# A change to a kernel

A Trainium2 kernel in raw Bass. Each change is traced through the code before it is run; then its result is given, and at the end why.

## The inputs

The reference program's inputs, by name, type and shape:

~~~text
x: float32 [128, 64, 512]
itok_B_1_198: int32 [128]
L0_cond_weights: float32 [200, 64, 64]
L0_ffn_W1: float32 [2048, 512]
L0_ffn_b1: float32 [2048]
L0_ffn_W2: float32 [512, 2048]
L0_ffn_b2: float32 [512]
~~~

## The kernel

This version passes the check below. Parts that the changes do not touch are left out, as marked.

~~~python
import concourse.bass as bass
from concourse import mybir
from concourse.alu_op_type import AluOpType as ALU
from contextlib import ExitStack
FP32 = mybir.dt.float32
FP16 = mybir.dt.float16
I32 = mybir.dt.int32
I16 = mybir.dt.int16
ACT = mybir.ActivationFunctionType
AX = mybir.AxisListType
RMAX = bass.bass_isa.ReduceOp.max
RADD = bass.bass_isa.ReduceOp.add
P = 128
def build(nc, x, cond, wcond, W1, b1, W2, b2, out):
    HALVES, _, C, _, T = x.shape
    B = cond.shape[0]
    S = wcond.shape[0]
    H = W2.shape[1] * P
    ROWS = B * C
    R = 512
    NB = ROWS // R
    RT = R // P
    KT = T // P
    HT = H // P
    WCH = 4
    HC = HT // WCH
    LOADS = 8
    THRESHOLD, QMAX, EPS = 0.05, 7.0, 1e-8
    TOP = float(2 ** 14)
    TINY = float(2.0 ** -100)
    TINY0 = float(2.0 ** -55)
    EXPONENT = 0x7F800000
    MAGIC = 1.5 * 2 ** 23
    HB = 4
    BB = R // C
    HALF = BB // 2
    DIRECT = 2
# ... lines 38 to 42 left out
    with ctx:
        def sb(name, shape, dt):
            return ctx.enter_context(nc.sbuf_tensor(name, shape, dt))
        def pb(name, shape, dt):
            return ctx.enter_context(nc.psum_tensor(name, shape, dt))
        def sem(name):
            return ctx.enter_context(nc.semaphore(name))
        NY = NB - 2
# ... lines 51 to 55 left out
        T2T = wts[:, KT * H:2 * KT * H].rearrange("p (j n) -> p j n", j=HT)
        hsp = wts[:, 2 * KT * H:].rearrange("p (a j r) -> p a j r", a=2, j=HT)
# ... lines 58 to 70 left out
        ALL = slice(0, 2)
        CUT = {0: [(slice(m, m + 1), slice(n, n + 1)) for m in (0, 1) for n in (0, 1)],
# ... lines 73 to 75 left out
        PIECES = [(b, m, n) for b in range(NB) for m, n in CUT.get(b, [(ALL, ALL)])]
        LAST_OF = {b: i for i, (b, _, _) in enumerate(PIECES)}
        BY_VECTOR = (0, 1, 3)
        def y_of(b):
            return y[:, b, :, :] if b < NY else (yx[:, :, :], psEnd[1])[b - NY]
        def y_piece(b, m, n):
            return (y_of(b) if b < NY else psEnd[b - NY]).rearrange("p (m n) t -> p m n t", m=2)[:, m, n, :]
        def q_piece(b, m, n):
            return y_piece(b, m, n).bitcast(I16).rearrange("p m n (t w) -> p m n t w", w=2)[:, :, :, :, 0]
        def x_piece(b, m, n):
            return xhalf[b][m.start] if b in xhalf else xtail[b][:, m, n, :]
        xd = yx[:, :, :]
        csp = yc[:, :, :].bitcast(FP16).rearrange("p r t -> p (r t)")\
            .rearrange("p (a k r) -> p a k r", a=2, k=KT)
        def f16(ap):
            return ap.bitcast(FP16).rearrange("p s r t -> p (s r t)")
        def flat(ap):
            return ap.rearrange("p s r t -> p (s r t)")
        w1s, w1abs, w2s = flat(y[:, 0:4, :, :]), flat(y[:, 4:8, :, :]), flat(y[:, 8:12, :, :])
        mask1, neg2, dump2 = f16(y[:, 12:14, :, :]), f16(y[:, 6:8, :, :]), f16(y[:, 0:4, :, :])
        t1_flat, t2_flat = wts[:, 0:KT * H], wts[:, KT * H:2 * KT * H]
        QUARTER = KT * H // WCH
# ... lines 98 to 103 left out
        cf1 = y[:, 4, :, :]
        dump_x = hsp[:, 0, 0:RT, :].rearrange("p j r -> p (j r)")
        def place(ap):
            return ap.rearrange("p (m n t) -> p m n t", m=2, n=2)
        t1_rows = t1_flat.bitcast(FP32).rearrange("p (w m n t) -> p w m n t", w=2, m=2, n=2)
# ... lines 109 to 119 left out
        APART = (7, 9, 10, 11, 12)
        XS = len(xtail)
# ... lines 122 to 124 left out
        def stat(n=1):
            s = [next(slots) for _ in range(n)]
            return st[:, s[0]:s[0] + n]
# ... lines 128 to 131 left out
        dl1, nd1, dl2, nd2 = stat(), stat(), stat(), stat()
# ... lines 133 to 136 left out
        xw, xwr, bxw, pxw, rxw, sxw = (stat(2) for _ in range(6))
# ... lines 138 to 146 left out
        psH = ps[:, 0:HB, :]
        psC = ps[:, HB:HB + 2, :].rearrange("p i (k r) -> p (i k) r", k=KT // 2)
        psY = ps[:, HB + 2:, :]
        psC0 = psY[:, :, :].rearrange("p i (k r) -> p (i k) r", k=KT // 2)
        psN1, psN2 = psH[:, HB - 1, :], ps[:, HB, 0:1]
        psY0 = [psY[:, 0, :], psY[:, 1, :], psH[:, 2, :], psH[:, 3, :]]
        def half_rows(half):
            return slice(half * HALF * C, (half + 1) * HALF * C)
        psEnd = [ps[:, 0:HB, :], ps[:, HB:, :]]
        cond_loaded, b1_loaded, b2_loaded = sem("cond_loaded"), sem("b1_loaded"), sem("b2_loaded")
        w1_loaded = [sem(f"w1_loaded{c}") for c in range(LOADS)]
        w2_loaded = [sem(f"w2_loaded{c}") for c in range(WCH)]
        w_gathered = [sem("w_gathered0"), sem("w_gathered1")]
        pool_waited = sem("pool_waited")
        consts_made, idx_made, ids_made = sem("consts_made"), sem("idx_made"), sem("ids_made")
        zero_made = sem("zero_made")
        diagonal_cleared, w_spread = sem("diagonal_cleared"), sem("w_spread")
        max1_part, max1_all = sem("max1_part"), sem("max1_all")
        xwb_part, xwb_all = sem("xwb_part"), sem("xwb_all")
        x0_summed = sem("x0_summed")
        mask1_made = sem("mask1_made")
        wd_gathered = [sem(f"wd_gathered{b}") for b in range(DIRECT)]
        c0_hi_made, c0_split = sem("c0_hi_made"), sem("c0_split")
        w1abs_made = sem("w1abs_made")
        relu_summed, relu2_summed = sem("relu_summed"), sem("relu2_summed")
        max2_part, max2_all = sem("max2_part"), sem("max2_all")
        sum1_part, sum1_all = sem("sum1_part"), sem("sum1_all")
        sum2_part, sum2_all = sem("sum2_part"), sem("sum2_all")
        delta1_ready, delta2_ready = sem("delta1_ready"), sem("delta2_ready")
        t1_made, t2_made = sem("t1_made"), sem("t2_made")
        n1_counted, n2_counted = sem("n1_counted"), sem("n2_counted")
        n_read, n2_read = sem("n_read"), sem("n2_read")
        xd_loaded, xdirect_loaded = sem("xd_loaded"), [sem(f"xdirect_loaded{b}") for b in range(DIRECT)]
        xw_part, xw_all, xscale_ready = sem("xw_part"), sem("xw_all"), sem("xscale_ready")
        xhi_made, x_split = sem("xhi_made"), sem("x_split")
        c_made, c_copied = sem("c_made"), sem("c_copied")
        cmax_part, cmax_all = sem("cmax_part"), sem("cmax_all")
        cscale_ready, hscale_ready = sem("cscale_ready"), sem("hscale_ready")
        chi_made, c_split = sem("chi_made"), sem("c_split")
        h_summed, g_made, hhi_made, h_split = sem("h_summed"), sem("g_made"), sem("hhi_made"), sem("h_split")
        quarters_used = sem("quarters_used")
        y_moved = sem("y_moved")
        y_summed, y_stored, y_maxed = sem("y_summed"), sem("y_stored"), sem("y_maxed")
        dve_step = sem("dve_step")
        ymax_part, ymax_all, q_ready = sem("ymax_part"), sem("ymax_all"), sem("q_ready")
        xt_loaded = [sem(f"xt_loaded{b}") for b in range(NB)]
        xt_half_loaded = {b: [sem(f"xt_half_loaded{b}_{m}") for m in (0, 1)] for b in xhalf}
        eighth_used = sem("eighth_used")
        q_rounded_vector, q_rounded, o_made = sem("q_rounded_vector"), sem("q_rounded"), sem("o_made")
# ... lines 196 to 198 left out
        def _(sp):
            def load_direct(b):
                sp.dma_start(xdirect[b].rearrange("p (m n) t -> p m n t", m=2), x_v[:, 2 * b:2 * b + 2, :, :]).then_inc(xdirect_loaded[b], 16)
            def load_half(n, half_block):
                for a in range(2):
                    sp.dma_start(xd[a * C:(a + 1) * C, :, :].rearrange("p (s n) t -> p s (n t)", s=2),
                                 x_cgs[:, bass.ds(half_block, 1), :, :].rearrange("c g s t -> c (g s) t"))\
                        .then_inc(xd_loaded, 16)
            def load_weight(to, source, pieces, loaded):
                size = KT * H // pieces
                for c in range(pieces):
                    part = slice(c * size, (c + 1) * size)
                    sp.dma_start(to[:, part], source[:, part]).then_inc(loaded[c], 16)
            load_weight(w1s, W1.rearrange("p c k h -> p (c k h)"), LOADS, w1_loaded)
            load_direct(0)
# ... lines 214 to 219 left out
            def transfers(b, m, n):
                cut = [slice(i, i + 1) for i in range(m.start, m.stop)] if b in APART else [m]
                return [(slice(2 * b + c.start, 2 * b + c.stop), x_piece(b, c, n), n) for c in cut]
            def rows_of(view, halves, n):
                return view[:, halves, n, :]
            def load_tail(b):
                for rows, to, n in transfers(b, ALL, ALL):
                    sp.dma_start(to, rows_of(x_v, rows, n)).then_inc(xt_loaded[b], 16)
            def load_half_tail(b, h):
                m = slice(h, h + 1)
                sp.dma_start(x_piece(b, m, ALL), rows_of(x_v, slice(2 * b + h, 2 * b + h + 1), ALL))\
                    .then_inc(xt_half_loaded[b][h], 16)
            sp.wait_ge(c_made, 2 * NB)
            for b in range(2):
                load_tail(b)
            sp.wait_ge(h_summed, NB * HT - HT // 2)
            load_tail(2)
            sp.wait_ge(h_summed, NB * HT)
            for b in range(3, 5):
                load_tail(b)
            sp.wait_ge(y_moved, 1)
            sp.wait_ge(y_maxed, (NB - 1) * RT)
            load_tail(5)
            sp.wait_ge(h_split, NB * HT)
            load_tail(6)
            sp.wait_ge(quarters_used, 1)
# ... lines 246 to 253 left out
            load_half_tail(11, 1)
            sp.wait_ge(y_summed, NB * RT)
            load_half_tail(12, 0)
            load_half_tail(12, 1)
# ... lines 258 to 267 left out
        def _(pool):
            def gather(b, columns):
                nc.gpsimd.tensor_copy(ids[:, :], columns).then_inc(ids_made, 1)
                pool.wait_ge(ids_made, b - DIRECT + 1)
                pool.sem_inc(pool_waited, 1)
                for j in range(BB):
                    nc.gpsimd.indirect_dma_start(
                        out=wg[:, j, :], out_offset=None, in_=w_rows[:, :],
                        in_offset=bass.IndirectOffsetOnAxis(ap=ids[:, j:j + 1], axis=0)).then_inc(w_gathered[j // HALF], 16)
            def gather_direct(b, tiles):
                for r in tiles:
                    nc.gpsimd.indirect_dma_start(
                        out=wg[:, b * RT + r, :], out_offset=None, in_=w_rows[:, :],
                        in_offset=bass.IndirectOffsetOnAxis(ap=idsd[:, b, r:r + 1], axis=0)).then_inc(wd_gathered[b], 16)
            pool.wait_ge(idx_made, 1)
            gather_direct(0, range(RT))
            gather_direct(1, range(0, 2))
            def all_max(part, count, out_ap, in_ap, all_sem):
                pool.wait_ge(part, count)
                pool.sem_inc(pool_waited, 1)
                nc.gpsimd.partition_all_reduce(out_ap, in_ap, P, RMAX).then_inc(all_sem, 1)
            def all_max_c(b):
                all_max(cmax_part, b, mr, ms, cmax_all)
            all_max(max1_part, 1, m1r, m1, max1_all)
            gather_direct(1, range(2, RT))
            pool.wait_ge(x0_summed, 1)
            all_max(xwb_part, 1, xwbr, xwb, xwb_all)
            pool.wait_ge(sum1_part, 1)
            nc.gpsimd.partition_all_reduce(rs1r, rs1s, P, RADD).then_inc(sum1_all, 1)
            pool.wait_ge(w_spread, DIRECT)
            gather(DIRECT, idx[:, DIRECT * BB:(DIRECT + 1) * BB])
            all_max(max2_part, 1, mx2r, mx2, max2_all)
            all_max_c(1)
            pool.wait_ge(sum2_part, 1)
            nc.gpsimd.partition_all_reduce(sum2r, sum2, P, RADD).then_inc(sum2_all, 1)
            all_max(xw_part, 1, xwr, xw, xw_all)
            all_max(xw_part, 2, xwr, xw, xw_all)
            def block_step(i, columns):
                all_max_c(i + 1)
                gather(i + 2, columns)
                for h in range(2):
                    all_max(xw_part, 2 * i + 1 + h, xwr, xw, xw_all)
            with pool.Fori(1, NB - 2) as i:
                pool.wait_ge(x_split, 2 * i)
                block_step(i, idx[:, bass.ds((i + 2) * BB, BB)])
            all_max_c(NB - 1)
            pool.wait_ge(ymax_part, 1)
            nc.gpsimd.partition_all_reduce(ymr, ym, P, RMAX).then_inc(ymax_all, 1)
        @block.tensor
        def _(pe):
            def condition(b, half):
                pe.wait_ge(x_split, 2 * (b - DIRECT) + half + 1)
                pe.wait_ge(c_copied, 2 * (b - 1) + half)
                for k in range(KT):
                    tk = slice(k * P, (k + 1) * P)
                    for j in range(HALF):
                        n = half * HALF + j
                        at = half * HALF + j % 2 * 2 + j // 2
                        for a in range(2):
                            last = nc.tensor.matmul(psC[:, k, j * C:(j + 1) * C], xs[:, at, tk], ws[:, a, n, :],
                                                    start=(a == 0), stop=(a == 1))
                last.then_inc(c_made, 1)
            def condition_direct(b, half, bank):
                for k in range(KT):
                    for j in range(RT // 2):
                        r = half * RT // 2 + j
                        last = nc.tensor.matmul(bank[:, k, j * P:(j + 1) * P], xdirect[b][:, r, k * P:(k + 1) * P],
                                                wdirect[:, r, :], start=True, stop=True)
                last.then_inc(c_made, 1)
            def first(b, j, wait_bank=True, wait_c=True):
                if wait_bank:
                    pe.wait_ge(g_made, HT * b + j - HB + 1)
                for k in range(KT):
                    if wait_c and j == 0 and k % (KT // 2) == 0:
                        pe.wait_ge(c_split, 2 * (b - 1) + k // (KT // 2) + 1)
                    for a in range(2):
                        last = nc.tensor.matmul(psH[:, j % HB, :], T1T[:, j // HC, k, j % HC * P:(j % HC + 1) * P],
                                                csp[:, a, k, :], start=(k == 0 and a == 0), stop=(k == KT - 1 and a == 1))
                last.then_inc(h_summed, 1)
            def second(b, r):
                pe.wait_ge(y_stored, RT * b + r - 1)
                for j in range(HT):
                    if r == 0:
                        pe.wait_ge(h_split, HT * b + j + 1)
                    for a in range(2):
                        last = nc.tensor.matmul(psY[:, r % 2, :], hsp[:, a, j, r * P:(r + 1) * P], T2T[:, j, :],
                                                start=(j == 0 and a == 0), stop=(j == HT - 1 and a == 1))
                last.then_inc(y_summed, 1)
            def quarter(ap, c, n):
                return ap[:, c * QUARTER + n * T:c * QUARTER + (n + 1) * T]
            def count1(c):
                pe.wait_ge(mask1_made, c + 1)
                for n in range(WCH):
                    last = nc.tensor.matmul(psN1, twos[:, :], quarter(mask1, c, n), start=(c == 0 and n == 0),
                                            stop=(c == WCH - 1 and n == WCH - 1))
                if c == WCH - 1:
                    last.then_inc(n1_counted, 1)
            def count2(c):
                for n in range(QUARTER // P):
                    at = c * QUARTER + n * P
                    last = nc.tensor.matmul(psN2, neg2[:, at:at + P], twos[:, 0:1], start=(c == 0 and n == 0),
                                            stop=(c == WCH - 1 and n == QUARTER // P - 1))
                if c == WCH - 1:
                    last.then_inc(n2_counted, 1)
            pe.wait_ge(consts_made, 1)
            pe.wait_ge(xdirect_loaded[0], 16)
            pe.wait_ge(w_spread, 1)
            condition_direct(0, 0, psC)
            condition_direct(0, 1, psC0)
            for c in range(WCH):
                count1(c)
            pe.wait_ge(c0_split, 2)
            for j in range(HT):
                pe.wait_ge(t1_made, j // HC + 1)
                if j == HB - 1:
                    pe.wait_ge(n_read, 1)
                first(0, j, wait_bank=j >= HB, wait_c=False)
                if j == 0:
                    pe.wait_ge(xdirect_loaded[1], 16)
                    pe.wait_ge(w_spread, 2)
                    condition_direct(1, 0, psC)
                    condition_direct(1, 1, psC0)
            pe.wait_ge(c_copied, 2)
            pe.wait_ge(g_made, HT)
            for j in range(HT):
                if j % HC == 0:
                    pe.wait_ge(t2_made, j // HC + 1)
                if j == 3 * HC:
                    for c in range(WCH):
                        count2(c)
                pe.wait_ge(h_split, j + 1)
                for r in range(RT):
                    for a in range(2):
                        last = nc.tensor.matmul(psY0[r], hsp[:, a, j, r * P:(r + 1) * P], T2T[:, j, :],
                                                start=(j == 0 and a == 0), stop=(j == HT - 1 and a == 1))
                    if j == HT - 1:
                        last.then_inc(y_summed, 1)
            for j in range(HT):
                if j in (2, 3):
                    pe.wait_ge(y_stored, j + 1)
                first(1, j)
            pe.wait_ge(n2_read, 1)
            def block_step(i):
                condition(i + 1, 0)
                second(i, 0)
                condition(i + 1, 1)
                second(i, 1)
                for r in range(2, RT):
                    second(i, r)
                for j in range(HT):
                    first(i + 1, j)
            with pe.Fori(1, NB - 1) as i:
                block_step(i)
            def last_second(r, j, last):
                for a in range(2):
                    ins = nc.tensor.matmul(psEnd[1][:, r, :], hsp[:, a, j, r * P:(r + 1) * P], T2T[:, j, :],
                                           start=(j == 0 and a == 0), stop=(last and a == 1))
                return ins
            pe.wait_ge(y_stored, RT * (NB - 1))
            pe.wait_ge(c_copied, 2 * (NB - 1))
            for j in range(3 * HT // 4):
                pe.wait_ge(h_split, HT * (NB - 1) + j + 1)
                for r in range(RT):
                    ins = last_second(r, j, False)
                if j % (HT // 4) == HT // 4 - 1:
                    ins.then_inc(quarters_used, 1)
            LATE = HT - 2
            def finish(r, from_j):
                for j in range(from_j, HT):
                    if r == 0:
                        pe.wait_ge(h_split, HT * (NB - 1) + j + 1)
                    ins = last_second(r, j, j == HT - 1)
                ins.then_inc(y_summed, 1)
            finish(0, 3 * HT // 4)
            finish(1, 3 * HT // 4)
# ... lines 443 to 449 left out
        def _(act):
            act.dma_start(condb[:, :], cond.rearrange("(a b) -> a b", a=1).to_broadcast([P, B])).then_inc(cond_loaded, 16)
            act.dma_start(b1t[:, :], b1).then_inc(b1_loaded, 16)
            def copy_c(b, half):
                act.wait_ge(c_made, 2 * b + half + 1)
                nc.scalar.activation(cf[:, :, half_rows(half)], psC[:, :, :], ACT.Copy, scale=cinv[:, half:half + 1]).then_inc(c_copied, 1)
            def copy_c_direct(b, half, bank):
                act.wait_ge(c_made, 2 * b + half + 1)
                nc.scalar.activation(cf1[:, :, half_rows(half)], bank, ACT.Copy).then_inc(c_copied, 1)
            def high_c0(half, bank):
                act.wait_ge(cscale_ready, 1)
                act.wait_ge(c_made, half + 1)
                nc.scalar.activation(csp[:, 0, :, half_rows(half)], bank, ACT.Copy, scale=s_c).then_inc(c0_hi_made, 1)
            def spread_w(b):
                act.wait_ge(wd_gathered[b], 16 * RT)
                nc.scalar.activation(wdirect[0:C, :, 0:C], wg[0:C, b * RT:(b + 1) * RT, :], ACT.Copy)
                nc.scalar.activation(wdirect[C:P, :, C:P], wg[C:P, b * RT:(b + 1) * RT, :], ACT.Copy).then_inc(w_spread, 1)
            def high_x(n, half):
                act.wait_ge(xscale_ready, n + 1)
                js = slice(half * HALF, (half + 1) * HALF)
                nc.scalar.activation(xs[:, js, :], xd, ACT.Copy, scale=sxw[:, 0:1])
                nc.scalar.activation(ws[:, 0, js, :], wg[:, js, :], ACT.Copy, scale=sxw[:, 1:2]).then_inc(xhi_made, 1)
            def high_c(b, cf=cf):
                act.wait_ge(cscale_ready, b + 1)
                act.wait_ge(c_copied, 2 * b)
                for k in (slice(0, KT // 2), slice(KT // 2, KT)):
                    nc.scalar.activation(csp[:, 0, k, :], cf[:, k, :], ACT.Copy, scale=s_c).then_inc(chi_made, 1)
            def gelu(b, j, wait_slot=True):
                act.wait_ge(h_summed, HT * b + j + 1)
                if wait_slot:
                    act.wait_ge(h_split, HT * b + j - HB + 1)
                nc.scalar.activation(g[:, j % HB, :], psH[:, j % HB, :], ACT.Gelu, bias=b1t[:, j:j + 1],
                                     scale=ascale).then_inc(g_made, 1)
            def high_h(b, j):
                act.wait_ge(g_made, HT * b + j + 1)
                nc.scalar.activation(hsp[:, 0, j, :], g[:, j % HB, :], ACT.Copy, scale=s_h).then_inc(hhi_made, 1)
            def hidden(b, beside, wait_c=True):
                act.wait_ge(hscale_ready, b + 1)
                if wait_c:
                    act.wait_ge(c_split, 2 * b)
                for j in range(HT):
                    gelu(b, j, wait_slot=j >= HB)
                    if j:
                        high_h(b, j - 1)
                    beside(j)
                high_h(b, HT - 1)
            act.wait_ge(zero_made, 1)
            nc.scalar.activation(first_gelu, zero, ACT.Gelu)
            def absolute(c):
                act.wait_ge(w1_loaded[c], 16)
                part = slice(c * QUARTER // 2, (c + 1) * QUARTER // 2)
                nc.scalar.activation(w1abs[:, part], w1s[:, part], ACT.Abs).then_inc(w1abs_made, 1)
            def relu1(c):
                part = slice(c * QUARTER, (c + 1) * QUARTER)
                nc.scalar.activation(t2_flat[:, part], w1abs[:, part], ACT.Relu, bias=nd1,
                                     accum_out=rs1[:, c:c + 1]).then_inc(relu_summed, 1)
            def relu2(c, side):
                part = slice(c * QUARTER, (c + 1) * QUARTER)
                nc.scalar.activation(dump2[:, (2 * c + side) * QUARTER:(2 * c + side + 1) * QUARTER], w2s[:, part], ACT.Relu, bias=nd2, scale=(1.0, -1.0)[side],
                                     accum_out=rs2[:, 2 * c + side:2 * c + side + 1]).then_inc(relu2_summed, 1)
            for c in range(LOADS):
                absolute(c)
            act.dma_start(b2b[:, :], b2.rearrange("(a n) -> a n", a=1).to_broadcast([P, T])).then_inc(b2_loaded, 16)
            act.wait_ge(diagonal_cleared, 1)
            spread_w(0)
            act.wait_ge(xdirect_loaded[0], 16)
            nc.scalar.activation(dump_x, xdirect[0].rearrange("p r t -> p (r t)"), ACT.Abs, accum_out=xwb[:, 0:1])\
                .then_inc(x0_summed, 1)
            act.wait_ge(delta1_ready, 1)
            act.wait_ge(w1abs_made, LOADS)
            relu1(0)
            high_c0(0, psC)
            high_c0(1, psC0)
            relu1(1)
            act.wait_ge(c_made, 2)
            spread_w(1)
            relu1(2)
            relu1(3)
            act.wait_ge(relu_summed, WCH)
            def beside_first(j):
                if j in (3, 5):
                    copy_c_direct(1, (j - 3) // 2, (psC, psC0)[(j - 3) // 2])
                if j == 11:
                    act.wait_ge(delta2_ready, 1)
                    act.wait_ge(t1_made, WCH)
                    for side in range(2):
                        relu2(0, side)
            hidden(0, beside_first, wait_c=False)
            for c in range(1, WCH):
                for side in range(2):
                    relu2(c, side)
            act.wait_ge(h_summed, HT)
            high_c(1, cf1)
            high_x(0, 0)
            hidden(1, lambda j: high_x(1, 1) if j == 5 else None)
            def block_step(i, last=False):
                act.wait_ge(h_split, HT * i + HT)
                copy_c(i + 1, 0)
                copy_c(i + 1, 1)
                high_c(i + 1)
                if not last:
                    high_x(2 * i, 0)
                hidden(i + 1, lambda j: high_x(2 * i + 1, 1) if j == 5 and not last else None)
            with act.Fori(1, NB - 2) as i:
                block_step(i)
            block_step(NB - 2, last=True)
            act.wait_ge(y_stored, RT * (NB - 1))
            nc.scalar.activation(psEnd[0], yx[:, :, :], ACT.Copy).then_inc(y_moved, 1)
            act.wait_ge(q_ready, 1)
            act.wait_ge(y_moved, 1)
            for i, piece in enumerate(PIECES):
# ... lines 561 to 563 left out
        def _(dve):
            steps = [0]
            def link(ins):
                steps[0] += 1
                ins.then_inc(dve_step, 1)
                dve.wait_ge(dve_step, steps[0])
            def bits(ap):
                return ap.bitcast(I32)
            def max_c(b, lk, cf=cf):
                dve.wait_ge(c_copied, 2 * b)
                lk(nc.vector.tensor_reduce(pm, cf, AX.X, ALU.max, apply_absolute_value=True))
                nc.vector.tensor_reduce(ms[:, 0:1], pm, AX.X, ALU.max)
                nc.vector.tensor_reduce(ms[:, 1:2], pm, AX.X, ALU.add).then_inc(cmax_part, 1)
            def scale_c(b, lk):
                dve.wait_ge(cmax_all, b)
                lk(nc.vector.tensor_scalar(bc, mr[:, 0:1], TINY, None, ALU.max))
                lk(nc.vector.tensor_scalar(bits(pc), bits(bc), EXPONENT, None, ALU.bitwise_and))
                lk(nc.vector.reciprocal(rc, pc))
                nc.vector.tensor_scalar(s_c, rc, TOP, None, ALU.mult).then_inc(cscale_ready, 1)
            def scale_h(b, lk):
                lk(nc.vector.tensor_scalar(bh, mr[:, 1:2], alpha1p, xwbr[:, 2:3], ALU.mult, ALU.add))
                lk(nc.vector.tensor_scalar(bh2, bh, TINY, None, ALU.max))
                lk(nc.vector.tensor_scalar(bits(ph), bits(bh2), EXPONENT, None, ALU.bitwise_and))
                lk(nc.vector.reciprocal(rh, ph))
                nc.vector.tensor_scalar(s_h, rh, TOP, None, ALU.mult)
                nc.vector.tensor_scalar(ascale, pc, 2.0 / TOP, alpha1, ALU.mult, ALU.mult).then_inc(hscale_ready, 1)
            def low_c(b, cf=cf):
                dve.wait_ge(cscale_ready, b + 1)
                for h in range(2):
                    dve.wait_ge(chi_made, 2 * (b - 1) + h + 1)
                    k = slice(h * KT // 2, (h + 1) * KT // 2)
                    nc.vector.scalar_tensor_tensor(out=csp[:, 1, k, :].rearrange("p k r -> p (k r)"),
                                                   in0=cf[:, k, :].rearrange("p k r -> p (k r)"), scalar=s_c,
                                                   in1=csp[:, 0, k, :].rearrange("p k r -> p (k r)"),
                                                   op0=ALU.mult, op1=ALU.subtract).then_inc(c_split, 1)
            def low_h(b, j):
                dve.wait_ge(hhi_made, HT * b + j + 1)
                nc.vector.scalar_tensor_tensor(out=hsp[:, 1, j, :], in0=g[:, j % HB, :], scalar=s_h,
                                               in1=hsp[:, 0, j, :], op0=ALU.mult, op1=ALU.subtract).then_inc(h_split, 1)
            def store_y(b, r, tile_y, bank=None):
                dve.wait_ge(y_summed, RT * b + r + 1)
                nc.vector.scalar_tensor_tensor(out=tile_y, in0=psY[:, r % 2, :] if bank is None else bank, scalar=yscale, in1=b2b[:, :],
                                               op0=ALU.mult, op1=ALU.add).then_inc(y_stored, 1)
            def max_y(b, r, tile_y, slot, wait_last=True):
                dve.wait_ge(y_stored, RT * b + r + 1)
                if wait_last:
                    dve.wait_ge(y_maxed, RT * b + r)
                nc.vector.tensor_reduce(slot, tile_y, AX.X, ALU.max, apply_absolute_value=True).then_inc(y_maxed, 1)
            def low_c0(half, bank):
                dve.wait_ge(c0_hi_made, half + 1)
                nc.vector.scalar_tensor_tensor(out=csp[:, 1, :, half_rows(half)], in0=bank, scalar=s_c,
                                               in1=csp[:, 0, :, half_rows(half)],
                                               op0=ALU.mult, op1=ALU.subtract).then_inc(c0_split, 1)
            def max_xw(n, half, b):
                dve.wait_ge(xd_loaded, 32 * n + 32)
                dve.wait_ge(w_gathered[half], 16 * HALF * (b - DIRECT) + 16 * HALF)
                js = slice(half * HALF, (half + 1) * HALF)
                nc.vector.tensor_reduce(xw[:, 0:1], xd, AX.XY, ALU.max, apply_absolute_value=True)
                nc.vector.tensor_reduce(xw[:, 1:2], wg[:, js, :], AX.XY, ALU.max, apply_absolute_value=True)\
                    .then_inc(xw_part, 1)
            def scale_xw(n, half, lk):
                dve.wait_ge(xw_all, n + 1)
                lk(nc.vector.tensor_scalar(bxw, xwr, TINY, None, ALU.max))
                lk(nc.vector.tensor_scalar(bits(pxw), bits(bxw), EXPONENT, None, ALU.bitwise_and))
                lk(nc.vector.reciprocal(rxw, pxw))
                nc.vector.tensor_scalar(sxw, rxw, TOP, None, ALU.mult).then_inc(xscale_ready, 1)
                lk(nc.vector.tensor_scalar(cinv[:, half:half + 1], pxw[:, 0:1], 1.0 / TOP, None, ALU.mult))
                lk(nc.vector.tensor_scalar(cinv[:, half:half + 1], cinv[:, half:half + 1], 1.0 / TOP, pxw[:, 1:2],
                                           ALU.mult, ALU.mult))
            def low_x(n, half):
                dve.wait_ge(xhi_made, n + 1)
                dve.wait_ge(xscale_ready, n + 1)
                js = slice(half * HALF, (half + 1) * HALF)
                def flat(ap):
                    return ap.rearrange("p b t -> p (b t)")
                low = flat(xs[C:P, js, :])
                nc.vector.scalar_tensor_tensor(out=low, in0=flat(xd[C:P, :, :]), scalar=sxw[C:P, 0:1], in1=low,
                                               op0=ALU.mult, op1=ALU.subtract)
                nc.vector.scalar_tensor_tensor(out=flat(ws[:, 1, js, :]), in0=flat(wg[:, js, :]), scalar=sxw[:, 1:2],
                                               in1=flat(ws[:, 0, js, :]), op0=ALU.mult, op1=ALU.subtract)\
                    .then_inc(x_split, 1)
# ... lines 645 to 661 left out
            link(nc.vector.tensor_scalar(idx[:, :], idt, float(C), pc64, ALU.mult, ALU.add))
            by_tile = idx[:, 0:DIRECT * BB].rearrange("p (b r s) -> p s b r", b=DIRECT, s=2)
            for s in range(2):
                side = slice(s * C, (s + 1) * C)
                last = nc.vector.tensor_copy(idsd[side, :, :], by_tile[side, s, :, :])
            last.then_inc(idx_made, 1)
            def max_w1(c):
                dve.wait_ge(w1_loaded[c], 16)
                part = slice(c * QUARTER // 2, (c + 1) * QUARTER // 2)
                return nc.vector.tensor_reduce(wm1[:, c:c + 1], w1s[:, part], AX.X, ALU.max, apply_absolute_value=True)
            for c in range(LOADS):
                last = max_w1(c)
                if c == 0:
                    dve.wait_ge(b1_loaded, 16)
                    nc.vector.tensor_reduce(xwb[:, 2:3], b1t[:, :], AX.X, ALU.max, apply_absolute_value=True)
            link(last)
            nc.vector.tensor_reduce(m1, wm1, AX.X, ALU.max).then_inc(max1_part, 1)
            dve.wait_ge(max1_all, 1)
            nc.vector.tensor_scalar(dl1, m1r, THRESHOLD, None, ALU.mult)
            link(nc.vector.tensor_scalar(nd1, m1r, -THRESHOLD, None, ALU.mult))
            dve.sem_inc(delta1_ready, 1)
            def quarter(ap, c):
                return ap[:, c * QUARTER:(c + 1) * QUARTER]
            def mask_w1(c):
                dve.wait_ge(w1abs_made, 2 * c + 2)
                nc.vector.tensor_scalar(quarter(mask1, c), quarter(w1abs, c), dl1, 0.5, ALU.is_gt, ALU.mult).then_inc(mask1_made, 1)
            def ternary1(c):
                dve.wait_ge(mask1_made, c + 1)
                nc.vector.scalar_tensor_tensor(out=quarter(t1_flat, c), in0=quarter(w1s, c), scalar=dl1, in1=quarter(mask1, c),
                                               op0=ALU.is_gt, op1=ALU.subtract).then_inc(t1_made, 1)
            mask_w1(0)
            dve.wait_ge(wd_gathered[0], 16 * RT)
            nc.vector.tensor_reduce(xwb[:, 1:2], wg[:, 0:RT, :], AX.XY, ALU.max, apply_absolute_value=True).then_inc(xwb_part, 1)
            mask_w1(1)
            mask_w1(2)
            dve.wait_ge(xwb_all, 1)
            link(nc.vector.tensor_scalar(bxw0, xwbr[:, 0:2], TINY0, None, ALU.max))
            link(nc.vector.tensor_scalar(bits(pxw0), bits(bxw0), EXPONENT, None, ALU.bitwise_and))
            link(nc.vector.tensor_scalar(pc, pxw0[:, 0:1], float(2 * C), pxw0[:, 1:2], ALU.mult, ALU.mult))
            link(nc.vector.reciprocal(rc, pc))
            nc.vector.tensor_scalar(s_c, rc, TOP, None, ALU.mult).then_inc(cscale_ready, 1)
            nc.vector.tensor_scalar(mr[:, 1:2], pc, 2.0 / P, None, ALU.mult)
            mask_w1(3)
            ternary1(0)
            dve.wait_ge(cscale_ready, 1)
            low_c0(0, psC)
            low_c0(1, psC0)
            dve.wait_ge(n1_counted, 1)
            nc.vector.tensor_reduce(n1, psN1, AX.X, ALU.add).then_inc(n_read, 1)
            ternary1(1)
            ternary1(2)
            dve.wait_ge(relu_summed, WCH)
            nc.vector.tensor_reduce(rs1s, rs1, AX.X, ALU.add).then_inc(sum1_part, 1)
            dve.wait_ge(n_read, 1)
            link(nc.vector.tensor_scalar(n1c, n1, 1.0, None, ALU.max))
            link(nc.vector.reciprocal(n1c, n1c))
            dve.wait_ge(sum1_all, 1)
            link(nc.vector.scalar_tensor_tensor(out=sm1, in0=n1, scalar=dl1, in1=rs1r, op0=ALU.mult, op1=ALU.add))
            link(nc.vector.tensor_scalar(alpha1, sm1, n1c, None, ALU.mult))
            link(nc.vector.tensor_scalar(alpha1p, alpha1, float(P), None, ALU.mult))
            scale_h(0, link)
            def max_w2(c):
                dve.wait_ge(w2_loaded[c], 16)
                return nc.vector.tensor_reduce(wm2[:, c:c + 1], quarter(w2s, c), AX.X, ALU.max, apply_absolute_value=True)
            def ternary2(c):
                link(nc.vector.tensor_scalar(quarter(neg2, c), quarter(w2s, c), nd2, None, ALU.is_lt))
                nc.vector.scalar_tensor_tensor(out=quarter(t2_flat, c), in0=quarter(w2s, c), scalar=dl2, in1=quarter(neg2, c),
                                               op0=ALU.is_gt, op1=ALU.subtract, accum_out=at2[:, c:c + 1]).then_inc(t2_made, 1)
            ternary1(3)
            low_h(0, 0)
            for c in range(WCH):
                last = max_w2(c)
                low_h(0, 2 * c + 1)
                if c < WCH - 1:
                    low_h(0, 2 * c + 2)
            link(last)
            nc.vector.tensor_reduce(mx2, wm2, AX.X, ALU.max).then_inc(max2_part, 1)
            low_h(0, 8)
            dve.wait_ge(max2_all, 1)
            nc.vector.tensor_scalar(dl2, mx2r, THRESHOLD, None, ALU.mult)
            link(nc.vector.tensor_scalar(nd2, mx2r, -THRESHOLD, None, ALU.mult))
            dve.sem_inc(delta2_ready, 1)
            dve.wait_ge(relu_summed, WCH)
            ternary2(0)
            for j in range(9, 12):
                low_h(0, j)
            ternary2(1)
            low_h(0, 12)
            ternary2(2)
            low_h(0, 13)
            max_c(1, link, cf1)
            ternary2(3)
            for j in range(14, HT):
                low_h(0, j)
            nc.vector.tensor_scalar(ph0, ph, 1.0 / TOP, None, ALU.mult)
            scale_c(1, link)
            scale_h(1, link)
            low_c(1, cf1)
            dve.wait_ge(n2_counted, 1)
            nc.vector.tensor_copy(at2[:, WCH:], psN2).then_inc(n2_read, 1)
            dve.wait_ge(t2_made, WCH)
            dve.wait_ge(n2_read, 1)
            nc.vector.tensor_reduce(sum2[:, 1:2], at2, AX.X, ALU.add)
            dve.wait_ge(relu2_summed, 2 * WCH)
            nc.vector.tensor_reduce(sum2[:, 0:1], rs2, AX.X, ALU.add).then_inc(sum2_part, 1)
            max_xw(0, 0, DIRECT)
            dve.wait_ge(sum2_all, 1)
            link(nc.vector.tensor_scalar(n2c, sum2r[:, 1:2], 1.0, None, ALU.max))
            link(nc.vector.reciprocal(n2c, n2c))
            link(nc.vector.scalar_tensor_tensor(out=sm2, in0=sum2r[:, 1:2], scalar=dl2, in1=sum2r[:, 0:1], op0=ALU.mult, op1=ALU.add))
            link(nc.vector.tensor_scalar(alpha2, sm2, n2c, None, ALU.mult))
            link(nc.vector.tensor_scalar(yscale, ph0, alpha2, None, ALU.mult))
            scale_xw(0, 0, link)
            dve.wait_ge(b2_loaded, 16)
            def hidden_step(i, lk, last_block):
                lk(nc.vector.tensor_scalar(yscale, ph, 1.0 / TOP, alpha2, ALU.mult, ALU.mult))
                for j in range(HT):
                    low_h(i + 1, j)
                    if last_block:
                        continue
                    if j == 1:
                        max_xw(2 * i + 1, 1, i + 2)
                    if j == 3:
                        scale_xw(2 * i + 1, 1, lk)
                    if j == 6:
                        low_x(2 * i + 1, 1)
            def block_step(i, tile_y, slot, lk, last_block=False):
                store_y(i, 0, tile_y(0))
                max_y(i, 0, tile_y(0), slot(0))
                max_c(i + 1, lk)
                scale_c(i + 1, lk)
                scale_h(i + 1, lk)
                store_y(i, 1, tile_y(1))
                low_c(i + 1)
                max_y(i, 1, tile_y(1), slot(1))
                if not last_block:
                    max_xw(2 * i, 0, i + 2)
                store_y(i, 2, tile_y(2))
                max_y(i, 2, tile_y(2), slot(2))
                if not last_block:
                    scale_xw(2 * i, 0, lk)
                    low_x(2 * i, 0)
                store_y(i, 3, tile_y(3))
                max_y(i, 3, tile_y(3), slot(3))
                hidden_step(i, lk, last_block)
            def tiles_of(b):
                return lambda r: y_of(b)[:, r, :], lambda r: ymax[:, RT * b + r:RT * b + r + 1]
            tile_y, slot = tiles_of(0)
            for r in range(RT):
                store_y(0, r, tile_y(r), psY0[r])
            for r in range(RT):
                max_y(0, r, tile_y(r), slot(r), wait_last=r > 0)
            low_x(0, 0)
            hidden_step(0, link, False)
            STEPS = 19
            start = steps[0] - STEPS
            with dve.Fori(1, NY) as i:
                done = [0]
                def lk(ins):
                    done[0] += 1
                    ins.then_inc(dve_step, 1)
                    dve.wait_ge(dve_step, STEPS * i + (start + done[0]))
                block_step(i, lambda r: y[:, bass.ds(i, 1), r, :].rearrange("p s t -> p (s t)"),
                           lambda r: ymax[:, bass.ds(RT * i + r, 1)], lk)
                assert done[0] == STEPS, done
            steps[0] += STEPS * (NY - 1)
            block_step(NB - 2, *tiles_of(NB - 2), link, last_block=True)
            tile_y, slot = tiles_of(NB - 1)
            for r in range(RT):
                store_y(NB - 1, r, tile_y(r), tile_y(r))
                max_y(NB - 1, r, tile_y(r), slot(r))
# ... lines 833 to 837 left out
            def rounded(i):
                nc.vector.tensor_scalar(y_piece(*PIECES[i]), y_piece(*PIECES[i]), qi, MAGIC, ALU.mult, ALU.add)\
                    .then_inc(q_rounded_vector, 1)
            def added(i):
                b = PIECES[i][0]
                if i in BY_VECTOR:
                    dve.wait_ge(q_rounded_vector, BY_VECTOR.index(i) + 1)
                else:
                    dve.wait_ge(q_rounded, i + 1 - sum(v < i for v in BY_VECTOR))
                if b in xhalf:
                    dve.wait_ge(xt_half_loaded[b][PIECES[i][1].start], 16)
                else:
                    dve.wait_ge(xt_loaded[b], 32 if b in APART else 16)
                nc.vector.scalar_tensor_tensor(out=x_piece(*PIECES[i]), in0=q_piece(*PIECES[i]), scalar=qs, in1=x_piece(*PIECES[i]),
                                               op0=ALU.mult, op1=ALU.add).then_inc(o_made, 1)
# ... lines 853 to 859 left out
_INS = ['x', 'itok_B_1_198', 'L0_cond_weights', 'L0_ffn_W1', 'L0_ffn_b1', 'L0_ffn_W2', 'L0_ffn_b2']
def kernel(**inputs):
# ... lines 862 to 868 left out
    for name in _INS:
# ... lines 870 to 880 left out
        args.append(nc.dram_tensor(f"in_{name}", a.shape, _mybir.dt.from_np(a.dtype), kind="ExternalInput").ap())
    out = nc.dram_tensor("out_0", arrays["in_x"].shape, FP32, kind="ExternalOutput").ap()
# ... lines 883 to 886 left out
~~~

## The check

Each version is built for the chip and then run in the instruction-level simulator with its race detector on. The run must end, and the outputs must be finite and agree with the reference within bounds. A version can fail by a data race, a semaphore race, a deadlock, NaN or inf, wrong values, a read of memory that it has not written, or a refusal by the build. The simulator fills memory that was never written with NaN and refuses most reads of bytes that still belong to an earlier tile.

## Change 1, to the kernel above

~~~diff
--- before.py
+++ after.py
@@ -174,6 +174,7 @@
         sum2_part, sum2_all = sem("sum2_part"), sem("sum2_all")
         delta1_ready, delta2_ready = sem("delta1_ready"), sem("delta2_ready")
         t1_made, t2_made = sem("t1_made"), sem("t2_made")
+        t1_begun = sem("t1_begun")
         n1_counted, n2_counted = sem("n1_counted"), sem("n2_counted")
         n_read, n2_read = sem("n_read"), sem("n2_read")
         xd_loaded, xdirect_loaded = sem("xd_loaded"), [sem(f"xdirect_loaded{b}") for b in range(DIRECT)]
@@ -298,9 +299,9 @@
             gather(DIRECT, idx[:, DIRECT * BB:(DIRECT + 1) * BB])
             all_max(max2_part, 1, mx2r, mx2, max2_all)
             all_max_c(1)
+            all_max(xw_part, 1, xwr, xw, xw_all)
             pool.wait_ge(sum2_part, 1)
             nc.gpsimd.partition_all_reduce(sum2r, sum2, P, RADD).then_inc(sum2_all, 1)
-            all_max(xw_part, 1, xwr, xw, xw_all)
             all_max(xw_part, 2, xwr, xw, xw_all)
             def block_step(i, columns):
                 all_max_c(i + 1)
@@ -378,7 +379,10 @@
                 count1(c)
             pe.wait_ge(c0_split, 2)
             for j in range(HT):
-                pe.wait_ge(t1_made, j // HC + 1)
+                if j == 0:
+                    pe.wait_ge(t1_begun, 1)
+                else:
+                    pe.wait_ge(t1_made, j // HC + 1)
                 if j == HB - 1:
                     pe.wait_ge(n_read, 1)
                 first(0, j, wait_bank=j >= HB, wait_c=False)
@@ -388,8 +392,22 @@
                     condition_direct(1, 0, psC)
                     condition_direct(1, 1, psC0)
             pe.wait_ge(c_copied, 2)
-            pe.wait_ge(g_made, HT)
-            for j in range(HT):
+            def second_of_first(j, r):
+                for a in range(2):
+                    last = nc.tensor.matmul(psY0[r], hsp[:, a, j, r * P:(r + 1) * P], T2T[:, j, :],
+                                            start=(j == 0 and a == 0), stop=(j == HT - 1 and a == 1))
+                if j == HT - 1:
+                    last.then_inc(y_summed, 1)
+            pe.wait_ge(t2_made, 1)
+            for j in range(2):
+                pe.wait_ge(h_split, j + 1)
+                for r in range(2):
+                    second_of_first(j, r)
+            for r in range(2, RT):
+                pe.wait_ge(g_made, HT - RT + r + 1)
+                for j in range(2):
+                    second_of_first(j, r)
+            for j in range(2, HT):
                 if j % HC == 0:
                     pe.wait_ge(t2_made, j // HC + 1)
                 if j == 3 * HC:
@@ -397,14 +415,10 @@
                         count2(c)
                 pe.wait_ge(h_split, j + 1)
                 for r in range(RT):
-                    for a in range(2):
-                        last = nc.tensor.matmul(psY0[r], hsp[:, a, j, r * P:(r + 1) * P], T2T[:, j, :],
-                                                start=(j == 0 and a == 0), stop=(j == HT - 1 and a == 1))
-                    if j == HT - 1:
-                        last.then_inc(y_summed, 1)
+                    second_of_first(j, r)
             for j in range(HT):
                 if j in (2, 3):
-                    pe.wait_ge(y_stored, j + 1)
+                    pe.wait_ge(y_stored, j - 1)
                 first(1, j)
             pe.wait_ge(n2_read, 1)
             def block_step(i):
@@ -529,17 +543,15 @@
             def beside_first(j):
                 if j in (3, 5):
                     copy_c_direct(1, (j - 3) // 2, (psC, psC0)[(j - 3) // 2])
-                if j == 11:
-                    act.wait_ge(delta2_ready, 1)
-                    act.wait_ge(t1_made, WCH)
-                    for side in range(2):
-                        relu2(0, side)
             hidden(0, beside_first, wait_c=False)
-            for c in range(1, WCH):
+            act.wait_ge(delta2_ready, 1)
+            act.wait_ge(t1_made, WCH)
+            for c in range(WCH):
+                if c == WCH - 1:
+                    act.wait_ge(h_summed, HT)
+                    high_c(1, cf1)
                 for side in range(2):
                     relu2(c, side)
-            act.wait_ge(h_summed, HT)
-            high_c(1, cf1)
             high_x(0, 0)
             hidden(1, lambda j: high_x(1, 1) if j == 5 else None)
             def block_step(i, last=False):
@@ -685,10 +697,12 @@
             def mask_w1(c):
                 dve.wait_ge(w1abs_made, 2 * c + 2)
                 nc.vector.tensor_scalar(quarter(mask1, c), quarter(w1abs, c), dl1, 0.5, ALU.is_gt, ALU.mult).then_inc(mask1_made, 1)
-            def ternary1(c):
+            def ternary1(c, tiles=slice(0, HC), made=t1_made):
+                def part(ap):
+                    return quarter(ap, c).rearrange("p (k h) -> p k h", k=KT)[:, :, tiles.start * P:tiles.stop * P]
                 dve.wait_ge(mask1_made, c + 1)
-                nc.vector.scalar_tensor_tensor(out=quarter(t1_flat, c), in0=quarter(w1s, c), scalar=dl1, in1=quarter(mask1, c),
-                                               op0=ALU.is_gt, op1=ALU.subtract).then_inc(t1_made, 1)
+                nc.vector.scalar_tensor_tensor(out=part(t1_flat), in0=part(w1s), scalar=dl1, in1=part(mask1),
+                                               op0=ALU.is_gt, op1=ALU.subtract).then_inc(made, 1)
             mask_w1(0)
             dve.wait_ge(wd_gathered[0], 16 * RT)
             nc.vector.tensor_reduce(xwb[:, 1:2], wg[:, 0:RT, :], AX.XY, ALU.max, apply_absolute_value=True).then_inc(xwb_part, 1)
@@ -702,10 +716,11 @@
             nc.vector.tensor_scalar(s_c, rc, TOP, None, ALU.mult).then_inc(cscale_ready, 1)
             nc.vector.tensor_scalar(mr[:, 1:2], pc, 2.0 / P, None, ALU.mult)
             mask_w1(3)
-            ternary1(0)
+            ternary1(0, slice(0, 1), t1_begun)
             dve.wait_ge(cscale_ready, 1)
             low_c0(0, psC)
             low_c0(1, psC0)
+            ternary1(0, slice(1, HC))
             dve.wait_ge(n1_counted, 1)
             nc.vector.tensor_reduce(n1, psN1, AX.X, ALU.add).then_inc(n_read, 1)
             ternary1(1)
@@ -757,6 +772,8 @@
             scale_c(1, link)
             scale_h(1, link)
             low_c(1, cf1)
+            max_xw(0, 0, DIRECT)
+            scale_xw(0, 0, link)
             dve.wait_ge(n2_counted, 1)
             nc.vector.tensor_copy(at2[:, WCH:], psN2).then_inc(n2_read, 1)
             dve.wait_ge(t2_made, WCH)
@@ -764,14 +781,13 @@
             nc.vector.tensor_reduce(sum2[:, 1:2], at2, AX.X, ALU.add)
             dve.wait_ge(relu2_summed, 2 * WCH)
             nc.vector.tensor_reduce(sum2[:, 0:1], rs2, AX.X, ALU.add).then_inc(sum2_part, 1)
-            max_xw(0, 0, DIRECT)
             dve.wait_ge(sum2_all, 1)
             link(nc.vector.tensor_scalar(n2c, sum2r[:, 1:2], 1.0, None, ALU.max))
             link(nc.vector.reciprocal(n2c, n2c))
             link(nc.vector.scalar_tensor_tensor(out=sm2, in0=sum2r[:, 1:2], scalar=dl2, in1=sum2r[:, 0:1], op0=ALU.mult, op1=ALU.add))
             link(nc.vector.tensor_scalar(alpha2, sm2, n2c, None, ALU.mult))
             link(nc.vector.tensor_scalar(yscale, ph0, alpha2, None, ALU.mult))
-            scale_xw(0, 0, link)
+            low_x(0, 0)
             dve.wait_ge(b2_loaded, 16)
             def hidden_step(i, lk, last_block):
                 lk(nc.vector.tensor_scalar(yscale, ph, 1.0 / TOP, alpha2, ALU.mult, ALU.mult))
@@ -807,11 +823,11 @@
             def tiles_of(b):
                 return lambda r: y_of(b)[:, r, :], lambda r: ymax[:, RT * b + r:RT * b + r + 1]
             tile_y, slot = tiles_of(0)
-            for r in range(RT):
+            for r in (2, 3, 0, 1):
                 store_y(0, r, tile_y(r), psY0[r])
+            dve.wait_ge(y_stored, RT)
             for r in range(RT):
                 max_y(0, r, tile_y(r), slot(r), wait_last=r > 0)
-            low_x(0, 0)
             hidden_step(0, link, False)
             STEPS = 19
             start = steps[0] - STEPS
~~~

### Trace

1. The diff, in its order.
- New semaphore `t1_begun`.
- Pool: the reduction for `xw_part` 1 moves ahead of the `sum2_part` reduction.
- PE: `first(0, 0)` waits on `t1_begun`; later j still wait on `t1_made`.
- PE: block 0's second matmul becomes `second_of_first`. Its j = 0, 1 part is split by r over `psY0`, and the wait `g_made, HT` becomes per-bank.
- PE: before `first(1, 2)` and `first(1, 3)`, `y_stored` goes from j + 1 to j - 1.
- ACT: all `relu2` follow `hidden(0)`, with `high_c(1, cf1)` before the last pair.
- DVE: `ternary1(0)` is split into tile 0 and tiles 1..3.
- DVE: `max_xw(0,0)` and `scale_xw(0,0)` move before the n2 work, and `low_x(0,0)` before the stores.
- DVE: stores go in order 2, 3, 0, 1, followed by `y_stored, RT`.

2. Sizes. `idx`-style constants give RT = 4. T = 512 matches one PSUM bank per `psY` row, so KT = 4. `j == 11` and `low_h(0, 12)` with WCH = 4 fit HT = 16 and HC = 4. QUARTER = 4*2048/4 = 2048 = KT * 512. The view `"p (k h) -> p k h"` with k = 4 gives h = 512, and tile 0 is columns 0:128 of each k.

3. Does `first(0, 0)` read only written weights? It reads `T1T[:, 0, k, 0:128]` for k = 0..3. The T1T view is in a left-out line, but its use `[j // HC, k, j % HC * P]` and the contiguous quarters agree with (c k h). The first piece writes exactly those columns and then increments `t1_begun`. Tiles 1..3 increment `t1_made` to 1, and j = 1..3 wait for 1. j = 4 waits for 2, j = 15 for 4. Four `t1_made` increments remain, all from DVE. The operands are partition plus two dims in SBUF, one per-partition scalar, same start partition: legal for VectorE.

4. Could the split stall? DVE issues piece 0, then `low_c0` twice (`c0_split` = 2), then tiles 1..3, then waits `n1_counted`. PE finished `count1` before `c0_split`, so that comes. At j = 3 PE waits `n_read`; DVE reads bank 3 without needing any `first`. `condition_direct(1, ...)` after j = 0 overwrites banks 4..7, already read by both `high_c0` and `low_c0`. No cycle.

5. Banks for block 0's second product: `psY0` is banks 6, 7, 2, 3. r = 0, 1 start after `c_copied` 2, which covers ACT's reads of `psC0` in 6 and 7. r = 2 waits `g_made` 16 - 4 + 2 + 1 = 15: gelu 14 has read 14 % 4 = bank 2. r = 3 waits 16: gelu 15 has read bank 3. While PE writes bank 2, ACT may read bank 3, a different bank. All sixteen `first(0, j)` were issued earlier on PE, whose matmuls the Trainium skill's tensor-engine page states complete in program order.

6. Is accumulation intact? Each r has its own bank. Start occurs only at j = 0, a = 0; j = 1 accumulates, then j = 2..15, with stop and `y_summed` at j = 15. `t2_made, 1` precedes j = 0; j = 4, 8, 12 wait 2, 3, 4. The skipped test at j = 0 is replaced by that explicit wait. `h_split` is waited for each j before its reads. `count2` still follows `t2_made` 4 and uses bank 4, disjoint.

7. Store order. `store_y(0, 2)` waits `y_summed` 3 and `store_y(0, 3)` waits 4; r = 0 and 1 then pass at once. `y_stored` 1, 2, 3, 4 now mean banks 2, 3, 6, 7. PE's `first(1, 2)` waits 1 (bank 2) and `first(1, 3)` waits 2 (bank 3). Would the loop's `second(1, 0)` be too early? It waits 4 + 0 - 1 = 3, bank 6 stored; `second(1, 1)` waits 4, bank 7 stored. A middle trip is unchanged. `max_y(0, 0)` waiting only for 1 would be wrong alone, but `dve.wait_ge(y_stored, RT)` stands before it.

8. ACT's moved `relu2`. `dump2` is y 0:4, over `w1s`. Both pieces of `ternary1(0)` read `w1s`; `t1_made, WCH` is kept and lies after both on DVE's FIFO. `cf1` is y 4, outside `dump2`, so `high_c` before `relu2(3)` reads intact data. `csp` is overwritten after `h_summed, HT`. Stores into y 0 come after DVE's `relu2_summed, 8`. Does `high_c(1)` stall? It needs `cscale_ready` 2, made after `low_h(0, 15)` and pool's `cmax_all` 1; neither needs `relu2`. `low_c(1)` needs `chi_made`, reached after three free `relu2` pairs.

9. Pool and DVE around xw. DVE: `max_xw` (`xw_part` 1), `scale_xw` waits `xw_all` 1, later `sum2_part`, `sum2_all`. Pool: cmax 1, xw 1, sum2, xw 2. The same order on both sides, so no crossing. The `pool_waited` increments keep their sequence since the sum2 reduction has none. The loads of `xd` are gated in left-out lines; the printed wait is still `xd_loaded, 32`, and the old code needed the same load before any `x_split`.

10. Earlier `xscale_ready`. ACT's `high_x(0, 0)` can write `xs` and `ws` before PE ends block 0's second product. PE then reads `hsp`, T2T, `neg2`, `twos`. The `xdirect`/`wdirect` reads ended at `c_made` 4, which ACT observed in `copy_c_direct`. The storage of `xs` and `ws` is in left-out lines, so an alias cannot be fully excluded, though the printed names do not suggest one.

11. `low_x(0, 0)` earlier. It waits `xhi_made` 1, which ACT gives after `relu2(3)` with no further DVE need except `xscale_ready` 1, already given. `x_split` 1 now frees `xd` earlier; the reads of `xd`, by ACT and DVE, precede it. `sxw` is rewritten only in `hidden_step` after that wait. `xw` is rewritten after `xw_all` 1. `cinv` is read by `copy_c(2, ...)` later.

12. Linked steps: `scale_xw` still contributes five, only moved, so `start = steps[0] - STEPS` stays right and the loop assert of 19 holds. `yscale` for block 0 uses `ph0`, saved before `scale_h(1)`; `hidden_step` rewrites it after the stores, as before. One added semaphore leaves the total below the 256 on the core, of which some are reserved.

13. Weighing: no reordered consumer loses its producer. The riskiest access is PE's reuse of banks 2, 3, 6 and 7 under renumbered `y_stored`; the loop order `(2, 3, 0, 1)` with waits 1, 2, 3, 4 closes it. The remaining doubt is storage aliasing in unseen lines. The expectation is that the version passes.

Verdict before the run: it passes the check (chance of passing: 90 in 100).

### Result

The version passed the check. It also gave the right result on a Trainium2 chip.

## Why change 1 passed

A near version failed with a data race:

~~~text
RaceCondition: Single-core race (core 0)
READ(y) without proper synchronization with prior op WRITE(y) which is DVE instruction #132, but this READ is only synchronized with DVE instructions through #130.
Prior Instruction I-2238 : DVE TensorScalarPtr wait:S[y_summed]>=1 out=[dt.float32@y_set:[[28672, 128], [1, 512]]] in=[dt.float32@ps_set+3072:[[4096, 128], [1, 512]], dt.float32@st_set+97:[[128, 128], [1, 1]], dt.float32@b2b_set:[[512, 128], [1, 512]]] op0=AluOpType.mult reverse0=False op1=AluOpType.add reverse1=False apply_transpose=False is_tensor_scalar_addr=False is_scalar_tensor_tensor=True is_tensor_tensor_scan=False negate_second_output=False  update:S[y_stored]++1
[cut]
~~~

From that version to this one:

~~~diff
--- before.py
+++ after.py
@@ -826,4 +826,5 @@
             for r in (2, 3, 0, 1):
                 store_y(0, r, tile_y(r), psY0[r])
+            dve.wait_ge(y_stored, RT)
             for r in range(RT):
                 max_y(0, r, tile_y(r), slot(r), wait_last=r > 0)
~~~

The place most easily broken is the renumbered `y_stored`. With stores in the order `(2, 3, 0, 1)`, a count of 1 means tile 2, yet `max_y(0, 0, ...)` by itself waits only for 1. `dve.wait_ge(y_stored, RT)` makes all four stores complete before any of the four maxima reads.

The near version lacks exactly that line. Its message names a prior write with `wait:S[y_summed]>=1` from `ps_set+3072`, which is 6 * 512, bank 6, `psY0[0]`: `store_y(0, 0, ...)`, DVE #132. The read was synchronized only through #130, likely the store of tile 2; the printed text does not name the reader, likely `max_y(0, 0, ...)`. In the old order count 1 was tile 0, which protected the same read.

The rule is in the message (the read needs synchronization with the prior write) and in the Trainium skill's vector-engine page: program order does not make a same-engine read-after-write safe. That page also says one intervening DVE op removed the stale read it measured, and tile 1's store lies between, so harm from the near version on the chip is unclear and not run.

PE's reuse holds too: `y_stored, j - 1` gives 1 and 2 for banks 2 and 3, and `second(1, 0)` and `second(1, 1)` wait 3 and 4 for banks 6 and 7.

The trace in hindsight. The forecast was right. Step 7 decided it: it saw that `max_y(0, 0)` "waiting only for 1 would be wrong alone" and named the closing wait; the near run confirms it. Step 13 ranked PE's bank reuse as riskiest instead, though its counts are correct.

Step 11 is false in "`sxw` is rewritten only in `hidden_step`": `block_step` also rewrites it through `scale_xw(2 * i, 0, lk)`. The next rewrite is still in `hidden_step`, so the conclusion stands.

Step 3 inferred the T1T view, step 9 left the `xd` load gates open and step 10 left the storage of `xs` and `ws` open, all in left-out lines. The passing simulator run shows no fault there, and the chip run gave the right result. Recounts of 19 links and 5 in `scale_xw` agree.

To carry over. When stores that share one counting semaphore are reordered, recompute which tile each count stands for at every consumer, including reads on the same VectorE queue that need a semaphore for their data.
